# A change to a kernel

A Trainium2 kernel in raw Bass. Each change is traced through the code before it is run; then its result is given, and at the end why.

## The inputs

The reference program's inputs, by name, type and shape:

~~~text
x: float32 [4, 1024, 256]
ctx_1024: float32 [4, 77, 256]
mask_BxS2_bf1: bool [4, 77]
g_xattn: float32 [1]
g_ffn: float32 [1]
L0_xattn_wq_w: float32 [256, 256]
L0_xattn_wq_b: float32 [256]
L0_xattn_wk_w: float32 [256, 256]
L0_xattn_wk_b: float32 [256]
L0_xattn_wv_w: float32 [256, 256]
L0_xattn_wv_b: float32 [256]
L0_xattn_wo_w: float32 [256, 256]
L0_xattn_wo_b: float32 [256]
L0_ffn_wf: float32 [256, 256]
L0_ffn_uf: float32 [256, 256]
L0_ffn_bf: float32 [256]
L0_ffn_wi: float32 [256, 256]
L0_ffn_ui: float32 [256, 256]
L0_ffn_bi: float32 [256]
L0_ffn_wc: float32 [256, 256]
L0_ffn_uc: float32 [256, 256]
L0_ffn_bc: float32 [256]
L0_ffn_wo: float32 [256, 256]
L0_ffn_uo: float32 [256, 256]
L0_ffn_bo: float32 [256]
L0_ffn_in_c: float32 [256]
~~~

## The kernel

This version passes the check below. Parts that the changes do not touch are left out, as marked.

~~~python
from contextlib import ExitStack
import concourse.bass as bass
from concourse import mybir
ALU = mybir.AluOpType
ACT = mybir.ActivationFunctionType
AX = mybir.AxisListType
F32 = mybir.dt.float32
F32R = mybir.dt.float32r
BF16 = mybir.dt.bfloat16
U8 = mybir.dt.uint8
P = 128
B, N, D, H, DH, NK, TOPK = 4, 1024, 256, 16, 16, 77, 64
KD = D // P
T = B * N // P
IT = T // 2
IB = N // (2 * P)
HK = H * NK
DROP = NK - TOPK
HB = 6
HC = P // DH
KC = (HK + P - 1) // P
VW = 3 * (DH + 1)
BIG = 2.0 ** 126
EPS = 1e-5
def chunk_heads(c):
    first = c * P // NK
    return first, (min((c + 1) * P, HK) - 1) // NK - first + 1
def rows(c):
    return min(P, HK - c * P)
def at_least(eng, sem, n, most=None):
    if isinstance(n, int):
        if most is not None:
            n = min(n, most)
        if n <= 0:
            return
    eng.wait_ge(sem, n)
def hold(eng, held, sem, n, most=None):
    if isinstance(n, int):
        at_least(eng, sem, n, most)
        return
    eng.wait_ge(sem, n)
    eng.sem_inc(held, 1)
def pipeline(eng, slot, start, last, begin, end):
    for i in range(start, last):
        for u in range(2):
            slot(i, u)
def own_banks(k):
    return isinstance(k, int) and k == IT - 2
def slot_is(i, n):
    return isinstance(i, int) and i == n
FIRST_HEADS = 12
PART = (2, 2, 0, 1)
SHARE = (4, 3, 1, 1)
def there(t, n=T):
    return not isinstance(t, int) or 0 <= t < n
FIRST, LAST = -3, IT + 1
BEGIN, END = IT + 1, IT + 1
def build(nc, x, ctxT, mask, w_attn, w_ffn, cols, brows, gates, out):
    x_rows = x.rearrange("b n d -> (b n) d")
    out_rows = out.rearrange("b n d -> (b n) d")
    with ExitStack() as stack:
        def sb(name, shape, dt=F32):
            return stack.enter_context(nc.sbuf_tensor(name, shape, dt))
        def ps(name, shape, dt=F32):
            return stack.enter_context(nc.psum_tensor(name, shape, dt))
        def sem(name):
            return stack.enter_context(nc.semaphore(name))
# ... lines 68 to 71 left out
        state_l = sb("state_l", [P, 3, KD, 2 * P], F32R)
        kbd = sb("kbd", [P, B, KD, HC, NK])
        vbd = sb("vbd", [P, B, KC, VW])
        wa = sb("wa", [P, 2, KD, D])
        wfh, wfl = sb("wfh", [P, 8, KD, D], F32R), sb("wfl", [P, 8, KD, D], F32R)
        col = sb("col", [P, 7, KD])
        half = sb("half", [P, 7, KD])
        kbias = sb("kbias", [P, KD])
        brow = sb("brow", [P, 3, D])
        tgbo = brow[:, 1]
        gcol = sb("gcol", [P, 2])
        tg = sb("tg", [P, 2])
# ... lines 84 to 94 left out
        qT = sb("qT", [P, KD, 2, P])
# ... lines 96 to 125 left out
        keysT = keysT.rearrange("p (m b n) -> p m b n", m=KD, b=B)
        vals = probT[0:NK, 1, 0:8, :].rearrange("p c n -> p (c n)").rearrange("p (b d) -> p b d", b=B)
        ustate = neg[:].rearrange("p u h n -> p (u h n)")[:, 0:IB * 2 * D]
        ustate = ustate.rearrange("p (j u d) -> p j u d", j=IB, u=2)
        s_ps = ps("s_ps", [P, 3, 512])
        pt_ps = [ps(f"pt_ps{n}", [P, 512]) for n in range(2)]
        c_ps = ps("c_ps", [P, 512])
        o_ps = ps("o_ps", [P, 512])
        g_ps = ps("g_ps", [P, 512])
        w_in, ctx_come, wqo_come, ffn_come = sem("w_in"), sem("ctx_come"), sem("wqo_come"), sem("ffn_come")
        x_in, held = sem("x_in"), sem("held")
        row_set = sem("row_set")
        pool_set, dve_set, act_set = sem("pool_set"), sem("dve_set"), sem("act_set")
        keys_ps, keys_sb, kbd_set = sem("keys_ps"), sem("keys_sb"), sem("kbd_set")
        vals_ps, vals_sb = sem("vals_ps"), sem("vals_sb")
        vrow_ps, vrow_sb = sem("vrow_ps"), sem("vrow_sb")
        ln1_stat, ln1_var, ln1_eps, rstd1 = sem("ln1_stat"), sem("ln1_var"), sem("ln1_eps"), sem("rstd1")
# ... lines 143 to 147 left out
        score_ps, raw_in, neg_in = sem("score_ps"), sem("raw_in"), sem("neg_in")
# ... lines 149 to 158 left out
        wfh_in, wfl_in, state_h_in, state_l_in = (
            sem("wfh_in"), sem("wfl_in"), sem("state_h_in"), sem("state_l_in"))
        gate_ps, gate_done, old_part, input_part, state_in = (
            sem("gate_ps"), sem("gate_done"), sem("old_part"), sem("input_part"), sem("state_in"))
        u_ps, u_in, sum_in, last_sum_in, h_in, fin_in, stored = (
            sem("u_ps"), sem("u_in"), sem("sum_in"), sem("last_sum_in"), sem("h_in"), sem("fin_in"),
            sem("stored"))
        setup_banks = (o_ps, g_ps, c_ps)
        def gate_bank(k, g):
            if own_banks(k):
                return s_ps[:, g]
            if isinstance(k, int) and k == IT - 1:
                return (g_ps[:], pt_ps[1][:], s_ps[:, 0])[g]
            return g_ps[:]
        def state_bank(j):
            return (g_ps[:], o_ps[:], s_ps[:, 2], s_ps[:, 1])[j]
        block = stack.enter_context(nc.Block())
        @block.sync
        def _(sp):
            sp.dma_start(ctx_in, ctxT.rearrange("(k p) n -> p k n", p=P)).then_inc(ctx_come, 16)
            sp.dma_start(wkv, w_attn[0:2].rearrange("a (k p) n -> p a k n", p=P)).then_inc(ctx_come, 16)
            sp.dma_start(col[:], cols.rearrange("p (a k) -> p a k", k=KD)).then_inc(w_in, 16)
            sp.dma_start(gcol[:], gates).then_inc(w_in, 16)
            def load(i):
                sp.dma_start(xres[:, bass.ds(2 * i, 2), :],
                             x_rows[bass.ds(2 * P * i, 2 * P), :].rearrange("(u p) d -> p u d", p=P)
                             ).then_inc(x_in, 16)
            load(0)
            sp.dma_start(mask8, mask.rearrange("p (b n) -> p b n", b=B)).then_inc(w_in, 16)
            sp.dma_start(brow[:], brows).then_inc(w_in, 16)
            sp.dma_start(wa[:], w_attn[2:4].rearrange("a (k p) n -> p a k n", p=P)).then_inc(wqo_come, 16)
            sp.wait_ge(x_in, 16)
            load(1)
            sp.dma_start(wf, w_ffn.rearrange("a (k p) n -> p a k n", p=P)).then_inc(ffn_come, 16)
            with sp.Fori(2, IT) as i:
                hold(sp, held, x_in, 16 * i)
                load(i)
            with sp.Fori(0, IB) as j:
                for b in range(B):
                    hold(sp, held, fin_in, B * j + b + 1)
                    sp.dma_start(out_rows[bass.ds(2 * P * (IB * b + j), 2 * P), :]
                                 .rearrange("(u p) d -> p u d", p=P),
                                 xres[:, bass.ds(2 * (IB * b + j), 2), :]).then_inc(stored, 16)
            sp.wait_ge(stored, 16 * IT)
        @block.gpsimd
        def _(pool):
            nc.gpsimd.memset(ident[:], 0.0).then_inc(pool_set, 1)
            nc.gpsimd.memset(cmask, 1.0).then_inc(pool_set, 1)
            nc.gpsimd.memset(hmask, 1.0).then_inc(pool_set, 1)
            nc.gpsimd.memset(minus_half[:], -0.5).then_inc(pool_set, 1)
            nc.gpsimd.memset(first_row[:], 0.0).then_inc(row_set, 1)
            pool.wait_ge(row_set, 1)
            nc.gpsimd.memset(first_row[0:1], 1.0).then_inc(row_set, 1)
            pool.wait_ge(pool_set, 4)
            nc.gpsimd.affine_select(out=ident[:], in_=ident[:], compare_op=ALU.not_equal, fill=1.0, base=0,
                                    pattern=[[-1, P]], channel_multiplier=1).then_inc(pool_set, 1)
            nc.gpsimd.affine_select(out=cmask, in_=cmask, compare_op=ALU.is_ge, fill=0.0, base=0,
                                    pattern=[[-DH, HC]], channel_multiplier=1).then_inc(pool_set, 1)
            nc.gpsimd.affine_select(out=hmask, in_=hmask, compare_op=ALU.is_ge, fill=0.0, base=0,
                                    pattern=[[P, KC], [-NK, H]], channel_multiplier=1).then_inc(pool_set, 1)
            pool.wait_ge(pool_set, 7)
            nc.gpsimd.affine_select(out=cmask, in_=cmask, compare_op=ALU.is_ge, fill=0.0, base=DH - 1,
                                    pattern=[[DH, HC]], channel_multiplier=-1).then_inc(pool_set, 1)
            nc.gpsimd.affine_select(out=hmask, in_=hmask, compare_op=ALU.is_ge, fill=0.0, base=NK - 1,
                                    pattern=[[-P, KC], [NK, H]], channel_multiplier=-1).then_inc(pool_set, 1)
            pool.wait_ge(pool_set, 9)
            for c in range(KC):
                h0, nh = chunk_heads(c)
                ones = vbd[:, :, c, :].rearrange("p b (h d) -> p b h d", d=DH + 1)[:, :, 0:nh, DH]
                nc.gpsimd.tensor_copy(ones, hmask[:, c:c + 1, h0:h0 + nh].broadcast_to([P, B, nh])
                                      ).then_inc(pool_set, 1)
            pool.wait_ge(dve_set, 6)
            def inverse_deviation(t, mv, ve, rs, nm, var_in, eps_in, rs_in, rstd, applied):
                hold(pool, held, var_in, t + 1)
                nc.gpsimd.tensor_scalar(ve[:], mv[:, 1:2], EPS, None, ALU.add).then_inc(eps_in, 1)
                at_least(pool, eps_in, t + 1)
                at_least(pool, applied, t)
                nc.gpsimd.tensor_tensor(rs[:], ve[:], minus_half[:], ALU.pow).then_inc(rs_in, 1)
                hold(pool, held, rs_in, t + 1)
                nc.gpsimd.tensor_scalar(nm[:], mv[:, 0:1], rs[:], -1.0, ALU.mult, ALU.mult).then_inc(rstd, 1)
            def residual(s):
                at_least(pool, biased, s + 1)
                hold(pool, held, attn_in, s + 1)
                nc.gpsimd.tensor_tensor(xres[:, bass.ds(s, 1), :], xres[:, bass.ds(s, 1), :],
                                        attn_sb[:].rearrange("p (o d) -> p o d", o=1), ALU.add).then_inc(x2_in, 1)
            def normalise(s):
                at_least(pool, ctx_in_sb, s + 1)
                at_least(pool, ctxT_ps, s)
                hold(pool, held, rden_in, s + 1)
                nc.gpsimd.tensor_tensor(ctxn[:].rearrange("p (h d) -> p h d", d=DH),
                                        ctx_sb[:].rearrange("p (h d) -> p h d", d=DH + 1)[:, :, 0:DH],
                                        rden[:].rearrange("p (h o) -> p h o", o=1).broadcast_to([P, H, DH]),
                                        ALU.mult).then_inc(ctxn_in, 1)
            def slot(i, u):
# ... lines 253 to 267 left out
                if there(t + 1):
                    s, v = t + 1, 1 - u
                    at_least(pool, min_in, s + 1)
                    nc.gpsimd.tensor_tensor(neg[:, v], neg[:, v],
                                            negmin[:, v].rearrange("p (h o) -> p h o", o=1)
                                            .broadcast_to([P, H, NK]), ALU.add).then_inc(neg_in, 1)
                if there(t - 1):
                    normalise(t - 1)
# ... lines 276 to 297 left out
            def input_gate(k):
                hold(pool, held, gate_done, 4 * k + 2)
                nc.gpsimd.tensor_scalar(gate_in[:, 1], gate_in[:, 1], 0.5, 0.5, ALU.mult, ALU.add
                                        ).then_inc(i_in, 1)
            def new_state(k):
# ... lines 303 to 309 left out
                hold(pool, held, input_part, k + 1)
                nc.gpsimd.tensor_tensor(state[:, :, bass.ds((k % IB) * 2 * P, 2 * P)],
                                        gate_in[:, 0].rearrange("p (k n) -> p k n", k=KD),
                                        gate_in[:, 1].rearrange("p (k n) -> p k n", k=KD), ALU.add
                                        ).then_inc(state_in, 1)
            def old_part_of(k):
                hold(pool, held, gate_done, 4 * (k) + 1)
                nc.gpsimd.tensor_scalar(gate_in[:, 0], gate_in[:, 0], 0.5, 0.5, ALU.mult, ALU.add
                                        ).then_inc(f_in, 1)
                hold(pool, held, f_in, k + 1)
                nc.gpsimd.tensor_tensor(gate_in[:, 0].rearrange("p (k n) -> p k n", k=KD),
                                        gate_in[:, 0].rearrange("p (k n) -> p k n", k=KD),
                                        state[:, :, bass.ds(((k) % IB) * 2 * P, 2 * P)], ALU.mult
                                        ).then_inc(old_part, 1)
            def state_low(k):
                hold(pool, held, state_h_in, k + 1)
                nc.gpsimd.tensor_tensor(state_l[:, bass.ds(k % 2, 1)].rearrange("p o k n -> p (o k) n"),
                                        state[:, :, bass.ds((k % IB) * 2 * P, 2 * P)],
                                        state_h[:, bass.ds(k % 2, 1)].bitcast(F32)
                                        .rearrange("p o k n -> p (o k) n"), ALU.subtract
                                        ).then_inc(state_l_in, 1)
            def last_sums(j):
                pool.wait_ge(u_in, j + 1)
                pool.wait_ge(gate_done, 4 * (IB * (B - 1) + j + 1))
                for b in range(SHARE[j], B):
                    nc.gpsimd.tensor_tensor(hpre[:, IB * b + j], hpre[:, IB * b + j], ustate[:, j], ALU.add
                                            ).then_inc(last_sum_in, 1)
            pipeline(pool, slot, FIRST, LAST, BEGIN, END)
# ... lines 338 to 340 left out
            input_gate(IT - 1)
            for j in range(2, IB):
                last_sums(j)
        @block.vector
        def _(dve):
            dve.wait_ge(w_in, 64)
            nc.vector.tensor_scalar(kbias[:], col[:, 1], -0.25, None, ALU.mult).then_inc(dve_set, 1)
            nc.vector.tensor_scalar(half[:], col[:], 0.5, None, ALU.mult).then_inc(dve_set, 1)
            nc.vector.tensor_scalar(mbias[:], mask8, -BIG, BIG, ALU.mult, ALU.add).then_inc(dve_set, 1)
            nc.vector.tensor_reduce(anyk[:], mask8, AX.X, ALU.max).then_inc(dve_set, 1)
            dve.wait_ge(dve_set, 4)
            nc.vector.tensor_scalar(escale[:], anyk[:], -1.0, None, ALU.mult).then_inc(dve_set, 1)
            dve.wait_ge(act_set, 1)
            nc.vector.tensor_scalar(tgbo, brow[:, 1], tg[:, 0:1], None, ALU.mult).then_inc(dve_set, 1)
            def set_up_keys():
                dve.wait_ge(pool_set, 9)
                dve.wait_ge(keys_sb, KD)
                for m in range(KD):
                    nc.vector.tensor_tensor(kbd[:, 0, m], keysT[:, m, 0:1, :].broadcast_to([P, HC, NK]),
                                            cmask.rearrange("p (h o) -> p h o", o=1).broadcast_to([P, HC, NK]),
                                            ALU.mult).then_inc(kbd_set, 1)
            def set_up_state():
                dve.wait_ge(pool_set, 9)
                nc.vector.tensor_copy(sel.rearrange("k (h n) -> k h n", h=H),
                                      ident[0:NK, 0:NK].rearrange("p (o n) -> p o n", o=1)
                                      .broadcast_to([NK, H, NK])).then_inc(dve_set, 1)
                for j in range(IB):
                    nc.vector.tensor_copy(state[:, :, j * 2 * P:(j + 1) * 2 * P],
                                          col[:, 6, :].rearrange("p (k o) -> p k o", o=1)
                                          .broadcast_to([P, KD, 2 * P])).then_inc(state_in, 1)
                for b in range(0, B, 2):
                    dve.wait_ge(vals_ps, b // 2 + 1)
                    nc.vector.tensor_tensor(vals[:, b:b + 2],
                                            setup_banks[b // 2][0:NK, 0:2 * D].rearrange("p (b d) -> p b d", b=2),
                                            brow[0:NK, 0:1].broadcast_to([NK, 2, D]), ALU.add
                                            ).then_inc(vals_sb, 1)
            def set_up_values(chunks):
                for c in chunks:
                    h0, nh = chunk_heads(c)
                    dve.wait_ge(vrow_ps, c + 1)
                    v_out = vbd[0:rows(c), :, c, :].rearrange("p b (h d) -> p b h d", d=DH + 1)[:, :, 0:nh, 0:DH]
                    v_in = setup_banks[c % 3][0:rows(c), 0:B * nh * DH]
                    nc.vector.tensor_tensor(v_out, v_in.rearrange("p (b h d) -> p b h d", b=B, d=DH),
                                            hmask[0:rows(c), c:c + 1, h0:h0 + nh].rearrange("p o (h d) -> p o h d", d=1)
                                            .broadcast_to([rows(c), B, nh, DH]), ALU.mult).then_inc(vrow_sb, 1)
            def largest(top, u, heads):
                for h in heads:
                    done = nc.vector.max(top[:, h], neg[:, u, h])
                return done
            def take_out(dst, top, u, heads):
                for h in heads:
                    done = nc.vector.match_replace(dst[:, u, h], top[:, h], neg[:, u, h], -BIG)
                return done
            def slot(i, u):
                t = 2 * i + u
                if u == 0 and slot_is(i, IT):
                    state_low(0)
                if there(t):
                    hold(dve, held, neg_in, t + 1)
                    largest(top1, u, range(FIRST_HEADS))
                if there(t):
                    largest(top1, u, range(FIRST_HEADS, H)).then_inc(top1_in, 1)
                if there(t - 2):
                    s = t - 2
                    hold(dve, held, x2_in, s + 1)
                    hold(dve, held, rstd2, s)
                    nc.vector.bn_stats(st2[:], xres[:, bass.ds(s, 1), :]).then_inc(ln2_stat, 1)
                if there(t):
                    hold(dve, held, top1_in, t + 1)
                    take_out(neg, top1, u, range(H - FIRST_HEADS))
                if there(t - 2):
                    hold(dve, held, ln2_stat, t - 1)
                    nc.vector.bn_aggr(mv2[:], st2[:]).then_inc(ln2_var, 1)
                if there(t):
                    take_out(neg, top1, u, range(H - FIRST_HEADS, H)).then_inc(left_in, 1)
                if u == 1 and slot_is(i, -1):
                    set_up_values(range(3))
                if there(t + 1):
                    s, v = t + 1, 1 - u
                    at_least(dve, raw_in, s + 1)
                    nc.vector.tensor_reduce(negmin[:, v], neg[:, v], AX.X, ALU.min, negate=True
                                            ).then_inc(min_in, 1)
                if slot_is(i, -2) and u == 1:
# ... lines 424 to 433 left out
                if there(t - 1):
                    s = t - 1
                    at_least(dve, ctxn_in, s)
                    at_least(dve, ctx_in_sb, t)
                    nc.vector.reciprocal(rden[:], ctx_sb[:].rearrange("p (h d) -> p h d", d=DH + 1)[:, :, DH]
                                         ).then_inc(rden_in, 1)
                if there(t + 5):
                    s = t + 5
                    hold(dve, held, x_in, 16 * (i + 3 + u))
                    hold(dve, held, rstd1, s)
                    nc.vector.bn_stats(st1[:], xres[:, bass.ds(s, 1), :]).then_inc(ln1_stat, 1)
                if there(t):
                    at_least(dve, top2_in, t + 1)
                    nc.vector.memset(top2[:, :, DROP - 8:8], -BIG).then_inc(top2_cut, 1)
                if there(t + 5):
                    hold(dve, held, ln1_stat, t + 6)
                    nc.vector.bn_aggr(mv1[:], st1[:]).then_inc(ln1_var, 1)
                if there(t):
                    at_least(dve, probT_ps, 3 * (t - 1))
# ... lines 453 to 456 left out
            def state_low(j):
                dve.wait_ge(last_h_in, j + 1)
                nc.vector.tensor_tensor(state_l[:, PART[j]], state[:, :, j * 2 * P:(j + 1) * 2 * P],
                                        state_h[:, PART[j]].bitcast(F32), ALU.subtract).then_inc(last_l_in, 1)
            def sums(j):
                dve.wait_ge(u_ps, j + 1)
                dve.wait_ge(kept_in, T)
                nc.vector.tensor_tensor(ustate[:, j], state_bank(j).rearrange("p (u d) -> p u d", u=2),
                                        brow[:, 2:3].broadcast_to([P, 2, D]), ALU.add).then_inc(u_in, 1)
                dve.wait_ge(u_in, j + 1)
                dve.wait_ge(gate_done, 4 * (IB * (B - 1) + j + 1))
                for b in range(SHARE[j]):
                    nc.vector.tensor_tensor(hpre[:, IB * b + j], hpre[:, IB * b + j], ustate[:, j], ALU.add
                                            ).then_inc(sum_in, 1)
            def finish(j):
                for b in range(B):
                    k = IB * b + j
                    dve.wait_ge(h_in, B * j + b + 1)
                    nc.vector.scalar_tensor_tensor(xres[:, 2 * k:2 * k + 2], hpre[:, k], tg[:, 1:2],
                                                   xres[:, 2 * k:2 * k + 2], ALU.mult, ALU.add
                                                   ).then_inc(fin_in, 1)
# ... lines 478 to 487 left out
            dve.wait_ge(i_in, IT)
            nc.vector.tensor_tensor(gate_in[:, 1], gate_in[:, 1], gate_in[:, 2], ALU.mult).then_inc(input_part, 1)
            dve.wait_ge(old_part, IT)
            dve.wait_ge(input_part, IT)
# ... lines 492 to 500 left out
        def _(act):
# ... lines 502 to 508 left out
            def exps(i, u, groups):
                s, v, b = 2 * i + u - 1, 1 - u, i // IB if u == 1 else (i - 1) // IB
                at_least(act, ctx_ps, s - 1)
                for g in groups:
# ... lines 513 to 518 left out
                    else:
                        nc.scalar.activation(probT[:, v, 8], bank[:, 0:P], ACT.Exp,
                                             scale=escale[:, bass.ds(b, 1)])
                        nc.scalar.activation(probT[0:rows(9), v, 9], bank[0:rows(9), P:2 * P], ACT.Exp,
                                             scale=escale[0:rows(9), bass.ds(b, 1)]).then_inc(probT_in, 1)
            def gate(k, g):
                hold(act, held, gate_ps, 4 * k + g + 1)
                if g == 3:
                    nc.scalar.activation(hpre[:, bass.ds(k, 1)].rearrange("p o u d -> p (o u d)"), c_ps[:],
                                         ACT.Copy).then_inc(gate_done, 1)
                    return
                for m in range(KD):
                    src = gate_bank(k, g)[:, m * 2 * P:(m + 1) * 2 * P]
                    if g < 2:
                        a = nc.scalar.activation(gate_in[:, g, m * 2 * P:(m + 1) * 2 * P], src, ACT.Tanh,
                                                 bias=half[:, 2 + g, m:m + 1], scale=0.5)
                    else:
                        a = nc.scalar.activation(gate_in[:, 2, m * 2 * P:(m + 1) * 2 * P], src, ACT.Tanh,
                                                 bias=col[:, 4, m:m + 1])
                a.then_inc(gate_done, 1)
            def state_high(k):
                hold(act, held, state_in, k + 1)
                hold(act, held, gate_ps, 4 * (k - 2) + 3)
                nc.scalar.activation(state_h[:, bass.ds(k % 2, 1)].rearrange("p o k n -> p (o k) n"),
                                     state[:, :, bass.ds((k % IB) * 2 * P, 2 * P)], ACT.Copy
                                     ).then_inc(state_h_in, 1)
            def tanhs(j):
                for b in range(B):
                    if b < SHARE[j]:
                        act.wait_ge(sum_in, sum(SHARE[:j]) + b + 1)
                    else:
                        act.wait_ge(last_sum_in, B * j - sum(SHARE[:j + 1]) + b + 1)
                    nc.scalar.activation(hpre[:, IB * b + j], hpre[:, IB * b + j], ACT.Tanh).then_inc(h_in, 1)
            def slot(i, u):
                t = 2 * i + u
# ... lines 554 to 579 left out
                if there(t + 1):
# ... lines 581 to 583 left out
                    flat = neg[:, v].rearrange("p h n -> p (h n)")
                    nc.scalar.activation(flat[:, 0:2 * HB * NK].rearrange("p (a n) -> p a n", a=2),
                                         s_ps[:, 0:2, 0:HB * NK], ACT.Copy)
                    nc.scalar.activation(flat[:, 2 * HB * NK:HK], s_ps[:, 2, 0:HK - 2 * HB * NK],
                                         ACT.Copy).then_inc(raw_in, 1)
                if u == 0 and there(t + 3):
# ... lines 590 to 606 left out
                if there(t + 4):
                    s = t + 4
                    at_least(act, xT_ps, s - 1)
                    hold(act, held, rstd1, s + 1)
                    nc.scalar.activation(xhat[:, u:u + 1], xres[:, bass.ds(s, 1), :], ACT.Identity,
                                         bias=nm1[:], scale=rs1[:]).then_inc(xhat_in, 1)
                if there(t - 2):
                    s = t - 2
                    at_least(act, yT_ps, i - 1)
                    hold(act, held, rstd2, s + 1)
                    nc.scalar.activation(yhat[:, u:u + 1], xres[:, bass.ds(s, 1), :], ACT.Identity,
                                         bias=nm2[:], scale=rs2[:]).then_inc(yhat_in, 1)
                if there(t - 1):
                    s = t - 1
                    at_least(act, ctxn_in, s)
                    at_least(act, ctx_ps, s + 1)
                    nc.scalar.activation(ctx_sb[:], c_ps[:, 0:H * (DH + 1)], ACT.Copy).then_inc(ctx_in_sb, 1)
                if u == 0 and there(i - 1, IT):
                    state_high(i - 1)
                if u == 0 and there(k, IT) and not slot_is(i, IT):
                    at_least(act, state_in, IB + k)
                    gate(k, 0)
                if u == 1 and slot_is(i, IT):
                    last_high(1)
                if there(t - 1):
                    s, v = t - 1, 1 - u
                    at_least(act, attn_ps, s - 1)
                    at_least(act, ctxT_ps, s + 1)
                    nc.scalar.activation(ctxnT[:, v].rearrange("p k n -> p (k n)"), o_ps[:, 0:KD * P],
                                         ACT.Copy).then_inc(ctxT_in, 1)
                if u == 1 and there(k, IT):
                    gate(k, 2)
                if u == 0 and slot_is(i, IT):
                    at_least(act, state_in, IB + k)
                    gate(k, 0)
                if u == 0 and there(i + 1, IT):
                    at_least(act, score_ps, 2 * i + 2)
                    at_least(act, q_ps, i + 2)
                    for m in range(KD):
                        qa = nc.scalar.activation(qT[:, m].rearrange("p u n -> p (u n)"),
                                                  c_ps[:, m * 2 * P:(m + 1) * 2 * P], ACT.Identity,
                                                  bias=col[:, 0, m:m + 1])
                    qa.then_inc(q_in, 1)
                if u == 1 and slot_is(i, IT):
                    gate(k, 3)
                if u == 1 and slot_is(i, -1):
                    act.wait_ge(wqo_come, 16)
                    nc.scalar.activation(wa[:, 1], wa[:, 1], ACT.Identity, scale=tg[:, 0:1]).then_inc(wo_set, 1)
                if u == 0 and slot_is(i, 0):
                    act.wait_ge(ffn_come, 16)
                    for n in range(8):
                        nc.scalar.activation(wfh[:, n], wf[:, n], ACT.Copy).then_inc(wfh_in, 1)
                if u == 1 and slot_is(i, IT - 1):
                    last_high(0)
                if u == 0 and slot_is(i, IT):
                    tanhs(0)
            def last_high(j):
                act.wait_ge(state_in, IT + j + 1)
                if j == 1:
                    act.wait_ge(u_ps, 1)
                elif j == 2:
                    act.wait_ge(gate_ps, 4 * (IT - 2) + 3)
                elif j == 3:
                    act.wait_ge(last_parts, 1)
                nc.scalar.activation(state_h[:, PART[j]], state[:, :, j * 2 * P:(j + 1) * 2 * P], ACT.Copy
                                     ).then_inc(last_h_in, 1)
            pipeline(act, slot, FIRST, LAST, BEGIN, END)
            act.wait_ge(gate_ps, 4 * (IT - 1))
            act.wait_ge(yT_ps, IT)
            nc.scalar.activation(yTh[:].rearrange("p k u n -> p (k u n)"), pt_ps[0][:], ACT.Copy
                                 ).then_inc(yT_in, 1)
            last_high(2)
            tanhs(1)
            act.wait_ge(state_in, IB + IT - 1)
            gate(IT - 1, 0)
            gate(IT - 1, 1)
            gate(IT - 1, 2)
            last_high(3)
            gate(IT - 1, 3)
            for j in range(2, IB):
                tanhs(j)
        @block.tensor
        def _(pe):
            mm = nc.tensor.matmul
            pe.wait_ge(ctx_come, 32)
            for m in range(KD):
                for k in range(KD):
                    last = mm(pt_ps[m][:, 0:B * NK], wkv[:, 0, k, m * P:(m + 1) * P], ctx_in[:, k],
                              start=(k == 0), stop=(k == KD - 1))
                last.then_inc(keys_ps, 1)
            for b in range(B):
                for k in range(KD):
                    last = mm(setup_banks[b // 2][0:NK, b % 2 * D:(b % 2 + 1) * D],
                              ctx_in[:, k, b * NK:(b + 1) * NK], wkv[:, 1, k, :],
                              start=(k == 0), stop=(k == KD - 1))
                if b % 2:
                    last.then_inc(vals_ps, 1)
            pe.wait_ge(keys_sb, KD)
            pe.wait_ge(pool_set, 9)
            pe.wait_ge(row_set, 2)
            def set_up_values():
                pe.wait_ge(dve_set, 7)
                pe.wait_ge(vals_sb, B // 2)
                for c in range(KC):
                    h0, nh = chunk_heads(c)
                    if c >= 3:
                        pe.wait_ge(vrow_sb, c - 2)
                    mm(setup_banks[c % 3][0:rows(c), 0:B * nh * DH], sel[:, c * P:c * P + rows(c)],
                       vals[:, :, h0 * DH:(h0 + nh) * DH], start=True, stop=True).then_inc(vrow_ps, 1)
            def transposes(s, u, groups):
                for g in groups:
                    at_least(pe, probT_in, 3 * s + (g == 2))
                    for c in range(4 * g, min(4 * g + 4, KC)):
                        last = nc.tensor.transpose(pt_ps[(u + g) % 2][0:rows(c), (c % 4) * P:(c % 4 + 1) * P],
                                                   kept[:, 1 - u].rearrange("p h n -> p (h n)")
                                                   [:, c * P:c * P + rows(c)], ident[:])
                    last.then_inc(probT_ps, 1)
            def of_state(k, g, m):
                return [(w[:, 2 * g + 1, kk, m * P:(m + 1) * P],
                         part[:, bass.ds(k % 2, 1), kk].rearrange("p o n -> p (o n)"))
                        for w, part in ((wfh, state_h), (wfh, state_l), (wfl, state_h)) for kk in range(KD)]
            def of_input(g, m, factors):
                return [(w[:, 2 * g, kk, m * P:(m + 1) * P], part[:, kk].rearrange("p u n -> p (u n)"))
                        for w, part in factors for kk in range(KD)]
            with_high, with_low = ((wfh, yTh), (wfl, yTh)), ((wfh, yTl),)
            def gate(k, g, chunks):
                for m in chunks:
                    dst = gate_bank(k, g)[:, m * 2 * P:(m + 1) * 2 * P]
                    products(dst, of_state(k, g, m) + of_input(g, m, with_high), stop=False)
                    if g == 0 and m == 0:
                        at_least(pe, yTl_in, k + 1)
                    done = products(dst, of_input(g, m, with_low), start=False)
                if chunks[-1] == KD - 1:
                    done.then_inc(gate_ps, 1)
            def products(dst, terms, start=True, stop=True, **checks):
                for n, (a, b) in enumerate(terms):
                    last = mm(dst, a, b, start=start and n == 0, stop=stop and n == len(terms) - 1, **checks)
                return last
            def turn_yhat(k):
                at_least(pe, yhat_in, 2 * k + 2)
                for uu in range(2):
                    for m in range(KD):
                        last = nc.tensor.transpose(pt_ps[0][:, m * 2 * P + uu * P:m * 2 * P + (uu + 1) * P],
                                                   yhat[:, uu, m * P:(m + 1) * P], ident[:])
                last.then_inc(yT_ps, 1)
            def out_input():
                for uu in range(2):
                    last = products(c_ps[:, uu * D:(uu + 1) * D],
                                    [(part[:, kk, uu], w[:, 6, kk, :]) for kk in range(KD)
                                     for w, part in ((wfh, yTh), (wfh, yTl), (wfl, yTh))])
                last.then_inc(gate_ps, 1)
            def out_state(j):
                pe.wait_ge(last_l_in, j + 1)
                if j == 0:
                    pe.wait_ge(gate_done, 4 * (IT - 3) + 3)
                elif j == 1:
                    pe.wait_ge(attn_in, T)
                else:
                    pe.wait_ge(gate_done, 4 * (IT - 2) + 3)
                for uu in range(2):
                    last = products(state_bank(j)[:, uu * D:(uu + 1) * D],
                                    [(part[:, PART[j], kk, uu * P:(uu + 1) * P], w[:, 7, kk, :]) for kk in range(KD)
                                     for w, part in ((wfh, state_h), (wfh, state_l), (wfl, state_h))])
                last.then_inc(u_ps, 1)
            def masks(i, v):
                at_least(pe, raw_in, 2 * i + 2 + v)
                for a in range(3):
                    n = min(HB, H - HB * a)
                    mm(s_ps[:, a, 0:n * NK], first_row[:],
                       mbias[:, bass.ds((i + 1) // IB, 1), :].broadcast_to([P, n, NK]), start=True, stop=True)
            def scores(i, v):
                at_least(pe, q_in, i + 2)
                for h0, h1 in ((0, HB), (HB, HC), (HC, 2 * HB), (2 * HB, H)):
                    m = h0 // HC
                    o = h0 % HB if h0 < 2 * HB else 0
                    last = mm(s_ps[:, h0 // HB, o * NK:(o + h1 - h0) * NK], qT[:, m, v],
                              kbd[:, bass.ds((i + 1) // IB, 1), m, h0 - m * HC:h1 - m * HC, :]
                              .rearrange("p b h n -> p (b h n)"), start=False, stop=True,
                              skip_group_check=True)
                last.then_inc(score_ps, 1)
            def slot(i, u):
                t = 2 * i + u
                k = i - 2
                if u == 0 and there(t + 1):
                    scores(i - 1, 1)
                if u == 0 and slot_is(i, IT):
                    out_state(0)
                if there(t + 3):
                    s = t + 3
                    at_least(pe, xhat_in, s + 1)
                    at_least(pe, probT_in, 3 * (t - 1), 3 * T)
                    at_least(pe, yT_in, k + u, IT)
                    at_least(pe, xT_in, s - 1)
                    for m in range(KD):
                        last = nc.tensor.transpose(pt_ps[1 - u][:, m * P:(m + 1) * P],
                                                   xhat[:, 1 - u, m * P:(m + 1) * P], ident[:])
                    last.then_inc(xT_ps, 1)
                if u == 1 and there(t + 1):
                    if slot_is(i, -1):
                        pe.wait_ge(kbd_set, KD)
                        pe.wait_ge(dve_set, 5)
                    if not (isinstance(i, int) and (i + 1) // IB == 0):
                        at_least(pe, kbd_set, KD * B)
                    masks(i, 0)
                    scores(i, 0)
                if u == 1 and slot_is(i, -1):
                    set_up_values()
# ... lines 814 to 818 left out
                if there(k, IT):
                    if u == 0:
# ... lines 821 to 823 left out
                        if own_banks(k):
                            pe.wait_ge(raw_in, T)
                        else:
                            at_least(pe, gate_done, 4 * k - 1)
                        gate(k, 0, (0,))
                    else:
                        if not own_banks(k):
                            at_least(pe, gate_done, 4 * k + 1)
# ... lines 832 to 835 left out
                if there(t - 1):
                    s, v = t - 1, 1 - u
                    b = i // IB if u == 1 else (i - 1) // IB
                    at_least(pe, ctx_in_sb, s)
                    if u == 1:
                        at_least(pe, q_in, i + 2, IT)
                    else:
                        at_least(pe, gate_done, 4 * k)
                    for c in range(KC):
                        h0, nh = chunk_heads(c)
                        if c % 4 == 0:
                            at_least(pe, probT_in, 3 * s + c // 4 + 1)
                        last = mm(c_ps[:, h0 * (DH + 1):(h0 + nh) * (DH + 1)], probT[0:rows(c), v, c],
                                  vbd[0:rows(c), bass.ds(b, 1), c, 0:nh * (DH + 1)]
                                  .rearrange("p b n -> p (b n)"),
                                  start=(c == 0), stop=(c == KC - 1), skip_group_check=True)
                    last.then_inc(ctx_ps, 1)
                if there(k, IT):
                    if u == 0:
                        gate(k, 0, (1,))
                    else:
                        if not own_banks(k):
                            at_least(pe, gate_done, 4 * k + 2)
                        gate(k, 2, (0, 1))
                if there(t - 1):
                    s, v = t - 1, 1 - u
                    at_least(pe, attn_in, s)
                    at_least(pe, ctxn_in, s + 1)
                    for m in range(KD):
                        last = nc.tensor.transpose(o_ps[:, m * P:(m + 1) * P], ctxn[:, m * P:(m + 1) * P],
                                                   ident[:])
                    last.then_inc(ctxT_ps, 1)
                if u == 0 and there(i + 1, IT):
                    at_least(pe, xT_in, 2 * i + 4)
                    at_least(pe, ctx_in_sb, t, T)
                    at_least(pe, gate_done, 4 * k)
                    if slot_is(i, -1):
                        pe.wait_ge(wqo_come, 16)
                    if slot_is(i, 0):
                        pe.wait_ge(vrow_sb, KC)
                    for m in range(KD):
                        for kk in range(KD):
                            last = mm(c_ps[:, m * 2 * P:(m + 1) * 2 * P], wa[:, 0, kk, m * P:(m + 1) * P],
                                      xT[:, kk].rearrange("p u n -> p (u n)"), start=(kk == 0),
                                      stop=(kk == KD - 1))
                    last.then_inc(q_ps, 1)
                if u == 1 and there(t + 2):
                    masks(i, 1)
                if u == 1 and there(k + 1, IT) and not slot_is(i, IT):
                    at_least(pe, probT_in, 3 * t, 3 * T)
                    at_least(pe, xT_in, t + 4, T)
                    turn_yhat(k + 1)
                if there(t - 1):
                    s, v = t - 1, 1 - u
                    at_least(pe, ctxT_in, s + 1)
                    if slot_is(i, 0):
                        pe.wait_ge(wo_set, 1)
                    for m in range(KD):
                        last = mm(o_ps[:, D:2 * D], ctxnT[:, v, m], wa[:, 1, m, :], start=(m == 0),
                                  stop=(m == KD - 1))
                    last.then_inc(attn_ps, 1)
                if u == 1 and there(k, IT):
                    at_least(pe, ctx_in_sb, t, T)
                    at_least(pe, q_in, i + 2, IT)
                    out_input()
            pipeline(pe, slot, FIRST, LAST, BEGIN, END)
            last_k = IT - 1
            pe.wait_ge(probT_in, 3 * T)
# ... lines 904 to 908 left out
            for g in range(3):
                for m in range(KD):
                    done = products(gate_bank(last_k, g)[:, m * 2 * P:(m + 1) * 2 * P],
                                    of_state(last_k, g, m), start=(m == 0), stop=False,
                                    skip_group_check=True)
            done.then_inc(last_parts, 1)
            pe.wait_ge(yT_in, IT)
            for g in range(3):
# ... lines 917 to 920 left out
                for m in range(KD):
                    done = products(gate_bank(last_k, g)[:, m * 2 * P:(m + 1) * 2 * P],
                                    of_input(g, m, with_low), start=False, skip_group_check=True)
                done.then_inc(gate_ps, 1)
            out_state(2)
            pe.wait_ge(gate_done, 4 * last_k)
            out_input()
            out_state(3)
def kernel(**inputs):
# ... lines 930 to 933 left out
    def get(name):
        return _np.asarray(inputs[name])
    def tr(name):
        return get(name).T
    cols = ["L0_xattn_wq_b", "L0_xattn_wk_b", "L0_ffn_bf", "L0_ffn_bi", "L0_ffn_bc", "L0_ffn_bo", "L0_ffn_in_c"]
    arrays = {
        "x": get("x"),
        "ctxT": get("ctx_1024")[:, ::-1].transpose(2, 0, 1).reshape(256, 4 * 77),
        "mask": _np.broadcast_to(get("mask_BxS2_bf1").view(_np.uint8)[:, ::-1].reshape(1, -1), (128, 4 * 77)),
        "w_attn": _np.stack([tr(f"L0_xattn_w{n}_w") for n in "kvqo"]),
        "w_ffn": _np.stack([tr(f"L0_ffn_{m}{n}") for n in "fico" for m in "wu"]),
# ... lines 945 to 950 left out
    args = [nc.dram_tensor(n, a.shape, _mybir.dt.from_np(a.dtype), kind="ExternalInput").ap()
            for n, a in arrays.items()]
    out = nc.dram_tensor("out_dram", (4, 1024, 256), _mybir.dt.float32, kind="ExternalOutput").ap()
# ... lines 954 to 957 left out
~~~

## The check

Each version is built for the chip and then run in the instruction-level simulator with its race detector on. The run must end, and the outputs must be finite and agree with the reference within bounds. A version can fail by a data race, a semaphore race, a deadlock, NaN or inf, wrong values, a read of memory that it has not written, or a refusal by the build. The simulator fills memory that was never written with NaN and refuses most reads of bytes that still belong to an earlier tile.

## Change 1, to the kernel above

~~~diff
--- before.py
+++ after.py
@@ -17,6 +17,8 @@
 HK = H * NK
 DROP = NK - TOPK
 HB = 6
+SCORE_TILES = ((0, 0, 0, 4, 0, 0), (64, 0, 4, 4, 1, 0), (0, 1, 0, 2, 0, 4), (64, 1, 4, 4, 2, 0), (0, 1, 2, 2, 1, 4))
+HEAD_RUNS = ((0, 4, 0), (4, 2, 8), (6, 4, 4), (10, 2, 10), (12, 4, 12))
 HC = P // DH
 KC = (HK + P - 1) // P
 VW = 3 * (DH + 1)
@@ -186,7 +188,12 @@
             load(0)
             sp.dma_start(mask8, mask.rearrange("p (b n) -> p b n", b=B)).then_inc(w_in, 16)
             sp.dma_start(brow[:], brows).then_inc(w_in, 16)
-            sp.dma_start(wa[:], w_attn[2:4].rearrange("a (k p) n -> p a k n", p=P)).then_inc(wqo_come, 16)
+            sp.dma_start(wa[:, 0], w_attn[2].rearrange("(k p) n -> p k n", p=P)).then_inc(wqo_come, 16)
+            for at, n, first in HEAD_RUNS:
+                for h in range(at, at + n, 2):
+                    row, k = h % HC * DH, h // HC
+                    sp.dma_start(wa[row:row + 2 * DH, 1, k, :],
+                                 w_attn[3, (first + h - at) * DH:(first + h - at + 2) * DH, :]).then_inc(wqo_come, 16)
             sp.wait_ge(x_in, 16)
             load(1)
             sp.dma_start(wf, w_ffn.rearrange("a (k p) n -> p a k n", p=P)).then_inc(ffn_come, 16)
@@ -370,10 +377,13 @@
                                           .broadcast_to([P, KD, 2 * P])).then_inc(state_in, 1)
                 for b in range(0, B, 2):
                     dve.wait_ge(vals_ps, b // 2 + 1)
-                    nc.vector.tensor_tensor(vals[:, b:b + 2],
-                                            setup_banks[b // 2][0:NK, 0:2 * D].rearrange("p (b d) -> p b d", b=2),
-                                            brow[0:NK, 0:1].broadcast_to([NK, 2, D]), ALU.add
-                                            ).then_inc(vals_sb, 1)
+                    for at, n, first in HEAD_RUNS:
+                        done = nc.vector.tensor_tensor(
+                            vals[:, b:b + 2, at * DH:(at + n) * DH],
+                            setup_banks[b // 2][0:NK, 0:2 * D].rearrange("p (b d) -> p b d", b=2)
+                            [:, :, first * DH:(first + n) * DH],
+                            brow[0:NK, 0:1, first * DH:(first + n) * DH].broadcast_to([NK, 2, n * DH]), ALU.add)
+                    done.then_inc(vals_sb, 1)
             def set_up_values(chunks):
                 for c in chunks:
                     h0, nh = chunk_heads(c)
@@ -650,7 +660,7 @@
                 if u == 1 and slot_is(i, IT):
                     gate(k, 3)
                 if u == 1 and slot_is(i, -1):
-                    act.wait_ge(wqo_come, 16)
+                    act.wait_ge(wqo_come, 16 + 16 * H // 2)
                     nc.scalar.activation(wa[:, 1], wa[:, 1], ACT.Identity, scale=tg[:, 0:1]).then_inc(wo_set, 1)
                 if u == 0 and slot_is(i, 0):
                     act.wait_ge(ffn_come, 16)
@@ -776,11 +786,9 @@
                        mbias[:, bass.ds((i + 1) // IB, 1), :].broadcast_to([P, n, NK]), start=True, stop=True)
             def scores(i, v):
                 at_least(pe, q_in, i + 2)
-                for h0, h1 in ((0, HB), (HB, HC), (HC, 2 * HB), (2 * HB, H)):
-                    m = h0 // HC
-                    o = h0 % HB if h0 < 2 * HB else 0
-                    last = mm(s_ps[:, h0 // HB, o * NK:(o + h1 - h0) * NK], qT[:, m, v],
-                              kbd[:, bass.ds((i + 1) // IB, 1), m, h0 - m * HC:h1 - m * HC, :]
+                for r0, m, h0, n, a, o in SCORE_TILES:
+                    last = mm(s_ps[:, a, o * NK:(o + n) * NK], qT[r0:r0 + P // 2, m, v],
+                              kbd[r0:r0 + P // 2, bass.ds((i + 1) // IB, 1), m, h0:h0 + n, :]
                               .rearrange("p b h n -> p (b h n)"), start=False, stop=True,
                               skip_group_check=True)
                 last.then_inc(score_ps, 1)
@@ -870,7 +878,7 @@
                     at_least(pe, ctx_in_sb, t, T)
                     at_least(pe, gate_done, 4 * k)
                     if slot_is(i, -1):
-                        pe.wait_ge(wqo_come, 16)
+                        pe.wait_ge(wqo_come, 16 + 16 * H // 2)
                     if slot_is(i, 0):
                         pe.wait_ge(vrow_sb, KC)
                     for m in range(KD):
~~~

### Trace

1. The hunks, in order.
- Constants: `SCORE_TILES` (row start, m, local head, count, bank, slot) and `HEAD_RUNS` (position, count, first head).
- sync: the one `wa` load becomes one load of `wa[:, 0]` plus several of `wa[row:row+32, 1, k, :]`, all on `wqo_come`.
- vector: `vals` is written in runs of heads, reading `setup_banks[0..1]` and `brow[:, 0]`, with one `vals_sb` increment per pair of batches.
- act: the `wqo_come` wait before scaling `wa[:, 1]` becomes `16 + 16 * H // 2`.
- tensor: `scores` goes from four K=128 matmuls to five K=64 matmuls into `s_ps` banks 0 to 2.
- tensor: the `wqo_come` wait before the q projection rises likewise.

2. Do the score tiles fill the same columns? NK is 77.
- (0,0,0,4,0,0): bank 0, columns 0 to 307, heads 0-3.
- (64,0,4,4,1,0): bank 1, columns 0 to 307, heads 4-7.
- (0,1,0,2,0,4): bank 0, columns 308 to 461, heads 8 and 9.
- (64,1,4,4,2,0): bank 2, columns 0 to 307, heads 12-15.
- (0,1,2,2,1,4): bank 1, columns 308 to 461, heads 10 and 11.
`masks` writes n = 6, 6, 4 heads, so 462, 462 and 308 columns. The cover is exact, and no matmul passes column 511.

3. Does half the contraction lose anything? `kbd` is `keysT` times `cmask`, whose two selects keep row p for local head h when 16h <= p <= 16h+15. Local heads 0-3 live in rows 0-63 and heads 4-7 in rows 64-127. Tiles with r0=0 take local heads 0-3, 0-1 and 2-3; tiles with r0=64 take 4-7. Every dropped product is a product with zero, so the sums are unchanged. The printed batch-0 writer covers all P rows of `kbd`; the other batches' writer is not printed, and its `kbd_set` wait is untouched.

4. Operand form. `qT[r0:r0+64, m, v]` is [64, 128]; the `kbd` slice is [64, 1, n, 77], flattened to [64, 77n]. Both start at partition 0 or 64, and the output starts at partition 0 with M=128. The Trainium skill's TensorE page allows row tiles to start at 0/32/64/96 when the operands' start partitions agree. They do. The output is fp32 in one bank per instruction.

5. Accumulation. `masks` has start=True on all 128 partitions of each bank, so it clears that bank's bits and sets its own columns' bits. The five scores have start=False and touch only those columns once. Each adds onto the mask, as intended. No score matmul clears another's bits.

6. Row tiles and banks. Bank 0 receives only tile r0=0, and bank 2 only r0=64. Bank 1 receives matmul 2 (r0=64) and matmul 5 (r0=0), with no semaphore between them. Can the two be in the bank at once? The Trainium skill's PSUM page says writes from different row tiles into one bank × quadrant collide if simultaneous, and that software must keep them apart.
The issue sequence is r0 = 0, 64, 0, 64, 0. Matmul 3 shares rows with matmul 1, and matmul 4 shares rows 64-127 with matmul 2. Thus matmul 4 cannot stream through those rows until matmul 2 has streamed its 308 columns. Matmuls start and end in program order by the TensorE page, so matmul 5 starts no earlier than matmul 4, hence after matmul 2's stream. Adjacent matmuls always name different banks: 0,1,0,2,1.
The mask matmuls before and after use all 128 rows, so neither row tile runs beside them. The residue is matmul 2's drain against matmul 5's first write: the page's in-order completion supports separation, but no semaphore proves it. A detector that treats row tiles as unordered streams would object. This remains the weak point.

7. Is one increment on the fifth matmul enough? ACT copies all of `s_ps` after `score_ps`. Matmuls complete in program order, and the skill calls a single increment on the last concurrent tile sound. The fifth's completion implies the other four.

8. Head permutation. Positions by bank and slot: 0-3 hold heads 0-3; 4-5 hold 8-9; 6-9 hold 4-7; 10-11 hold 10-11; 12-15 hold 12-15. `HEAD_RUNS` is (0,4,0), (4,2,8), (6,4,4), (10,2,10), (12,4,12), the same map. ACT's copy flattens bank 0, bank 1, then bank 2 into `neg`, so attention is in position order. `vals` columns `at*DH` receive source columns `first*DH`; for run 2, columns 64-95 take 128-159. `vbd`, `hmask` and the context therefore work by position. The mask is per key, equal for all heads.

9. Output weight rows. The inner loop gives h = 0,2 | 4 | 6,8 | 10 | 12,14, eight DMAs.
- h=0: row 0, k 0, heads 0-1. h=2: row 32, heads 2-3.
- h=4: row 64, heads 8-9. h=6: row 96, heads 4-5.
- h=8: row 0, k 1, heads 6-7. h=10: row 32, heads 10-11.
- h=12: row 64, heads 12-13. h=14: row 96, heads 14-15.
All 256 rows of `wa[:, 1]` are written once, none past 128, and they match the position of `ctxn`. Source and destination are both [32, 256].

10. `wqo_come`. Increments: 16 for `wa[:, 0]` plus 8 × 16 = 144. Waits: `16 + 16 * H // 2` = 16 + 256 // 2 = 144. Could a partial mix of DMAs satisfy it? No: 144 is the full total, so every engine of all nine has landed. The sync queue issues them with no new wait, so no cycle arises. ACT scales `wa[:, 1]` after 144, and `wo_set` still guards the first output projection.

11. `vals_sb`. Five DVE adds per pair of batches, increment on the fifth. The runs are disjoint and cover 4+2+4+2+4 = 16 heads. The VectorE queue is strict FIFO, so the fifth's completion follows the earlier four. The total is 2, matching `pe.wait_ge(vals_sb, B // 2)`. PSUM reads follow `vals_ps` 1 and 2, and PE rewrites bank 0 only after `vals_sb` 2. Each PSUM input view is [77, 2, 16n], as are the output and the broadcast bias. One input is PSUM and one SBUF, which is legal.

12. Parts of `slot`, `exps`, `new_state` and `kernel` are not printed; no printed line shows another use of head order that would break.

13. Weighing. Arithmetic, permutation, counts and waits all close. The riskiest access is matmul 5's write to bank 1 after matmul 2 from the other row tile; matmul 4, `(64, 1, 4, 4, 2, 0)`, on matmul 2's rows, stands between them, and in-order starts then separate the two. The forecast is a pass, with a bank conflict reported by the detector as the main alternative.

Verdict before the run: it passes the check (chance of passing: 60 in 100).

### Result

The version failed with a data race.

~~~text
PsumBankConflict: PSUM bank conflict (core 0): PE WRITE(s_ps) and the earlier PE WRITE(s_ps) both use PSUM bank 1, partitions 0-31, and nothing orders them: the earlier instruction is PE instruction #27 and engine PE is only synchronized with PE instructions through #20. PSUM collision: two Tensor Engine matmuls from different row tiles (stationary operands at SBUF partitions 64 and 0, tiling mode 64x128) write the same PSUM bank quadrant (partitions 0-127 and 0-127) without ordering. The PE array runs different row tiles of one tiling mode concurrently; on trn2 this is NRT error 1004 (PSUM_COLLISION) at 4 or more fp32 columns per matmul and silently wrong sums at 1-2 columns.
Prior Instruction I-5731 :  PE Matmult out=[dt.float32@s_ps_set+512:[[1536, 128], [1, 308]]] in=[dt.float32@kbd_set+315700:[[4928, 64], [1, 308]], dt.float32@qT_set+32768:[[512, 64], [1, 128]]] start_tensor_calc=False stop_tensor_calc=True tile_size=(64, 128) tile_position=(64, 0) 
Current Instruction I-5734 :  PE Matmult out=[dt.float32@s_ps_set+820:[[1536, 128], [1, 154]]] in=[dt.float32@kbd_set+770:[[4928, 64], [1, 154]], dt.float32@qT_set+256:[[512, 64], [1, 128]]] start_tensor_calc=False stop_tensor_calc=True tile_size=(64, 128) tile_position=(0, 0)  update:S[score_ps]++1
~~~

## Trying a fix

Step 6 names this pair: PE #27, `(64, 0, 4, 4, 1, 0)`, writes bank 1 at +512, and `(0, 1, 2, 2, 1, 4)` follows at +820 from row 0. Program order is insufficient between these two row tiles in one bank; this fix makes the fifth matmul wait for the second's completion increment.

~~~diff
--- before.py
+++ after.py
@@ -148,4 +148,5 @@
         xhat_in, xT_ps, xT_in = sem("xhat_in"), sem("xT_ps"), sem("xT_in")
         q_ps, q_in = sem("q_ps"), sem("q_in")
+        bank1_ps = sem("bank1_ps")
         score_ps, raw_in, neg_in = sem("score_ps"), sem("raw_in"), sem("neg_in")
         min_in, top1_in, left_in, top2_in, top2_cut, kept_in = (
@@ -788,8 +789,12 @@
                 at_least(pe, q_in, i + 2)
                 for r0, m, h0, n, a, o in SCORE_TILES:
+                    if a == 1 and r0 == 0:
+                        at_least(pe, bank1_ps, 2 * i + 3 + v)
                     last = mm(s_ps[:, a, o * NK:(o + n) * NK], qT[r0:r0 + P // 2, m, v],
                               kbd[r0:r0 + P // 2, bass.ds((i + 1) // IB, 1), m, h0:h0 + n, :]
                               .rearrange("p b h n -> p (b h n)"), start=False, stop=True,
-                              skip_group_check=True)
+                               skip_group_check=True)
+                    if a == 1 and r0 == P // 2:
+                        last.then_inc(bank1_ps, 1)
                 last.then_inc(score_ps, 1)
             def slot(i, u):
~~~

`scores(-1, 0)` waits for 1, and each later call for one more, matching one increment per call. The wait stands after the increment on the same queue, so it cannot deadlock. Bank 0 has only row tile 0 and bank 2 only row tile 64; `raw_in` separates successive calls. The new risks are one more semaphore and a second fault in left-out head-order code; both seem small. Chance of passing: 86 in 100.

The patched version passed the check.

The run confirms that the wait on `bank1_ps` orders the fifth tile behind the second in every call, and that the counts `2 * i + 3 + v` match; the patched version was not run on a chip. This cures the fault and keeps all five tiles at 64 rows. It gives up any overlap of the fifth tile with the second. A 128-row fifth matmul is another candidate, not run; its extra `kbd` rows are zero by the printed writer for batch 0, and the writer for the other batches is left out.

## Why change 1 failed

The deciding rule is on the Trainium skill's PSUM page: different row tiles may not write one bank × quadrant at once, and software must synchronise them. Disjoint columns do not help. Before the change `scores` also wrote bank 1 twice, but with 128-row operands, hence no row tiles. Overlapping writes would give error 1004 on a chip. Whether these two overlap, with the fourth tile between them, is not run and unclear.

The trace in hindsight. Step 6 found the right pair and admitted "no semaphore proves it", but it took in-order completion as support for separation. Step 13 dropped the drain: "in-order starts then separate the two". The TensorE page says that a matmul's drain overlaps the next one's fill, so the fourth tile can start while the second drains. The fifth, on rows 0-63, has to wait for the third's stream through those rows, not for the second's writes. Ending in order does not keep the fifth's first writes behind the second's last.

A two-column table of bank and `r0` over the five tiles shows bank 1 with both 64 and 0. Step 13 did call this the riskiest access; with no synchronisation printed between the two, it should have been the forecast and not the alternative. The counts in steps 2, 8, 10 and 11 hold.

To carry over. When a matmul is cut into row tiles, list the PSUM bank and start row of each; two different row tiles of one tiling mode writing one bank × quadrant need a synchronisation between them, and issue order or an intervening matmul does not supply it.
